# A change to a kernel

A Trainium2 kernel in raw Bass. Each change is traced through the code before it is run; then its result is given, and at the end why.

## The inputs

From the reference program:

~~~python
kernel_name = 'mk_flamingo_gated_d1_seqx_r4_d9bd2f'
~~~

The reference program's inputs, by name, type and shape:

~~~text
x: float32 [4, 1024, 256]
ctx_768: float32 [4, 154, 192]
g_xattn: float32 [1]
g_ffn: float32 [1]
L0_xattn_Wq: float32 [256, 1024]
L0_xattn_Wk: float32 [192, 1024]
L0_xattn_Wv: float32 [192, 1024]
L0_xattn_Wo: float32 [1024, 256]
L0_xattn_bo: float32 [256]
L0_ffn_up: float32 [8, 512, 256]
L0_ffn_gate: float32 [8, 512, 256]
L0_ffn_down: float32 [8, 256, 512]
L0_ffn_router: float32 [8, 256]
L0_ffn_w_up_s: float32 [512, 256]
L0_ffn_w_gate_s: float32 [512, 256]
L0_ffn_w_down_s: float32 [256, 512]
~~~

## The kernel

This version passes the check below. Parts that the changes do not touch are left out, as marked.

~~~python
from contextlib import ExitStack
import concourse.bass as bass
from concourse import mybir
P = 128
ALU = mybir.AluOpType
ACT = mybir.ActivationFunctionType
F32 = mybir.dt.float32
F32R = mybir.dt.float32r
I32 = mybir.dt.int32
BF16 = mybir.dt.bfloat16
AX_X = mybir.AxisListType.X
EPS = 1e-5
TILES = 4
BLK = TILES * P
def first(n):
    return isinstance(n, int) and n == 0
def attention(nc, x, ctxT, g_xattn, Wq, Wk, Wv, Wo, bo, x1_dram, xn2_dram):
    B, Nq, D = x.shape
# ... lines 19 to 23 left out
    NC = D // P
    KP = DC // 2
    PK = 2 * KEYS
    NB = B * Nq // BLK
# ... lines 28 to 31 left out
    with ExitStack() as ctx:
        def sb(name, shape, dt=F32):
            return ctx.enter_context(nc.sbuf_tensor(name, shape, dt))
        def sem(name):
            return ctx.enter_context(nc.semaphore(name))
# ... lines 37 to 51 left out
        xT = [sb(f"xT_{s}", [P, NC, BLK], F32R) for s in ("hi", "lo")]
# ... lines 53 to 55 left out
        tg = sb("tg", [P, 1])
# ... lines 57 to 62 left out
        ps = ctx.enter_context(nc.psum_tensor("ps", [P, 8, 512], F32))
# ... lines 64 to 73 left out
        w_in = [sem(f"w{i}_in") for i in range(5)]
        ident0 = sem("ident0"); ident_done = sem("ident_done"); zeroed = sem("zeroed")
        w_hi = sem("w_hi"); w_lo = sem("w_lo")
        gate_in = sem("gate_in"); tg_done = sem("tg_done"); tbo_done = sem("tbo_done")
        cx_in = sem("cx_in"); cx_hi = sem("cx_hi"); cx_lo = sem("cx_lo")
        kv_done = sem("kv_done"); kv_hi = sem("kv_hi"); kv_lo = sem("kv_lo")
        x_in = sem("x_in"); ln1 = sem("ln1"); xn_done = sem("xn_done"); xb_done = sem("xb_done")
        xt_done = sem("xt_done"); xt_hi = sem("xt_hi"); xt_lo = sem("xt_lo")
        q_done = sem("q_done"); q_hi = sem("q_hi"); q_lo = sem("q_lo")
        s_done = sem("s_done"); max_done = sem("max_done"); exp_done = sem("exp_done")
        rden_done = sem("rden_done"); p_done = sem("p_done")
        t_done = sem("t_done"); pt_hi = sem("pt_hi"); pt_lo = sem("pt_lo")
        pv_done = sem("pv_done"); o_hi = sem("o_hi"); o_lo = sem("o_lo")
        wo_done = sem("wo_done"); x1_done = sem("x1_done"); ln2 = sem("ln2"); xn2_done = sem("xn2_done")
        x1_out = sem("x1_out"); xn2_out = sem("xn2_out")
        chain = sem("chain"); pool_go = sem("pool_go"); dve_go = sem("dve_go")
        xb = x.rearrange("b (k t p) c -> (b k) p t c", t=TILES, p=P)
        x1b = x1_dram.rearrange("(n t p) c -> n p t c", t=TILES, p=P)
        xn2b = xn2_dram.rearrange("(n t p) c -> n p t c", t=TILES, p=P)
# ... lines 93 to 95 left out
        def _(sp):
            def load_ctx(b):
                sp.wait_ge(cx_lo, b + 1)
                sp.dma_start(cx_raw[:, :, 0:KEYS], cxb[b]).then_inc(cx_in, 16)
                sp.dma_start(cx_raw[:, :, KEYS:KEYS + MID], cxb[b, :, :, KA:KEYS]).then_inc(cx_in, 16)
                sp.dma_start(cx_raw[:, :, KEYS + MID:KEYS + P], cxb[b, :, :, 0:MID]).then_inc(cx_in, 16)
            def load_weight(i):
                w, _, p, m, stage = WEIGHTS[i]
                sp.dma_start(stage[0:p].rearrange("p (k n) -> p k n", k=m),
                             w.rearrange("(k p) n -> p k n", p=p)).then_inc(w_in[i], 16)
            sp.sem_inc(cx_lo, 1)
            load_weight(0)
            load_ctx(0)
            sp.dma_start(xw[:, 0], xb[0]).then_inc(x_in, 16)
            sp.dma_start(gate[:, :], g_xattn.rearrange("(a b) -> a b", a=1).broadcast_to([P, 1])).then_inc(gate_in, 16)
            sp.dma_start(tbo[:, :], bo.rearrange("(a b) -> a b", a=1).broadcast_to([P, D])).then_inc(gate_in, 16)
            load_weight(1)
            for i, before in ((2, 1), (3, 2), (4, 4)):
                sp.wait_ge(w_lo, before)
                load_weight(i)
            sp.wait_ge(w_lo, 5)
            def block_io(n, k, more):
                if more:
                    sp.wait_ge(x1_out, 16 * n + 1)
                    sp.dma_start(xw[:, 1 - k], xb[n + 1]).then_inc(x_in, 16)
                sp.wait_ge(x1_done, 4 * n + 8)
                sp.dma_start(x1b[n], xw[:, k]).then_inc(x1_out, 16)
                sp.wait_ge(xn2_done, n + 2)
                sp.dma_start(xn2b[n], xn).then_inc(xn2_out, 16)
            sp.sem_inc(x1_out, 1)
# ... lines 126 to 131 left out
            sp.wait_ge(x1_out, 16 * NB + 1)
            sp.wait_ge(xn2_out, 16 * NB + 1)
        @block.gpsimd
        def _(pool):
            pool.sem_inc(xn2_out, 1)
            pool.sem_inc(xn_done, 1)
            pool.sem_inc(xn2_done, 1)
            pool.memset(ident[:, :], 0.0).then_inc(ident0, 1)
            pool.wait_ge(ident0, 1)
            pool.affine_select(out=ident[:, :], in_=ident[:, :], compare_op=ALU.not_equal, fill=1.0,
                               base=0, pattern=[[-1, P]], channel_multiplier=1).then_inc(ident_done, 1)
# ... lines 143 to 145 left out
            def apply_ln1(n, k):
                pool.wait_ge(ln1, n + 1)
                pool.wait_ge(xn2_out, 16 * (n - 1) + 1 if not first(n) else 1)
                pool.sem_inc(pool_go, 1)
                for t in range(TILES):
                    pool.tensor_scalar(xn[:, t, :], xw[:, k, t, :], sc[0][:, 3, t:t + 1], sc[0][:, 4, t:t + 1],
                                       ALU.mult, ALU.add).then_inc(xn_done, 1)
            def add_bias(n, k):
                pool.wait_ge(xn_done, 4 * n + 5)
                pool.tensor_tensor(xw[:, k], xw[:, k], tbo[:, :].unsqueeze(1).broadcast_to([P, TILES, D]),
                                   ALU.add).then_inc(xb_done, 1)
            def apply_ln2(n, k, last):
# ... lines 158 to 160 left out
                pool.sem_inc(pool_go, 1)
# ... lines 162 to 165 left out
            def normalise(n, p):
                pool.wait_ge(rden_done, 8 * n + p + 1)
                pool.tensor_tensor(prob[:, p % 3].rearrange("p t (h k) -> p (t h) k", h=2),
                                   prob[:, p % 3].rearrange("p t (h k) -> p (t h) k", h=2),
                                   rden[:, p % 3].rearrange("p t h -> p (t h)").unsqueeze(2)
                                   .broadcast_to([P, 2 * TILES, KEYS]), ALU.mult).then_inc(p_done, 1)
# ... lines 172 to 178 left out
            def blk(n, k, last):
                for p in range(3, PAIRS):
                    normalise(n, p)
                    if p == 5 and not last:
                        apply_ln1(n + 1, 1 - k)
                    if p == 6 and not last:
                        add_bias(n + 1, 1 - k)
                if not last:
                    for p in range(3):
                        normalise(n + 1, p)
                apply_ln2(n, k, last)
# ... lines 190 to 195 left out
        def _(act):
            act.sem_inc(exp_done, 4)
            def weight_high(i):
                _, w, p, m, stage = WEIGHTS[i]
                act.wait_ge(w_in[i], 16)
                act.copy(w[0][:, :, :].rearrange("p k n -> p (k n)"), stage[0:p]).then_inc(w_hi, 1)
            def xt_high(n, c):
                act.wait_ge(xt_done, 2 * n + c + 1)
                act.copy(xT[0][:, c, :], ps[:, BQ, :]).then_inc(xt_hi, 1)
            def q_high(n, p):
                act.wait_ge(q_done, 8 * n + p + 1)
                act.copy(qT[0][:, p % 4, :], ps[:, BQ, :]).then_inc(q_hi, 1)
# ... lines 208 to 216 left out
            def pt_high(n, p, c):
                act.wait_ge(t_done, 3 * (8 * n + p) + c + 5)
                act.copy(pT[0][0:CH[c][1], c, :], ps[0:CH[c][1], BT + (3 * p + c) % 2, :]).then_inc(pt_hi, 1)
            def o_high(n, p):
                act.wait_ge(pv_done, 8 * n + p + 1)
                act.copy(oT[0][:, p, :], ps[:, BV, :]).then_inc(o_hi, 1)
            def cx_high(b):
                act.wait_ge(kv_done, 8 * b + 1)
                act.wait_ge(cx_in, 48 * b + 48)
                act.copy(cx[0][:, :, :], cx_raw[:, :, :]).then_inc(cx_hi, 1)
# ... lines 227 to 233 left out
            def v_high(b, j):
                r, c = V_PARTS[j]
                act.wait_ge(kv_done, 8 * b + j + 6)
                act.copy(vst[0][r, :, c], ps[r, BT + j, :].rearrange("p (a d) -> p a d", d=DH)).then_inc(kv_hi, 1)
# ... lines 238 to 270 left out
            def blk(n, b, k, last):
                for p in range(2, PAIRS):
                    step(n, b, k, p, last)
                if last:
                    o_high(n, 7)
                    return
                exps(n + 1, 0, 3)
                o_high(n, 7)
                exps(n + 1, 1, 0)
                q_high(n + 1, 2)
                exps(n + 1, 1, 1)
                q_high(n + 1, 3)
                exps(n + 1, 1, 2)
                if k == 1:
                    for j in range(4):
                        v_high(b + 1, j)
                for p in range(2):
                    step(n + 1, b + k, 1 - k, p, False)
# ... lines 289 to 291 left out
            act.activation(tg[:, :], gate[:, :], ACT.Tanh).then_inc(tg_done, 1)
# ... lines 293 to 318 left out
        def _(dve):
            def low(out, src, hi, done):
                dve.tensor_tensor(out, src, hi.bitcast(F32), ALU.subtract).then_inc(done, 1)
            dve.sem_inc(x1_done, 4)
            dve.sem_inc(o_lo, 1)
            dve.sem_inc(pt_lo, 2)
            def weight_low(i):
                _, w, p, m, stage = WEIGHTS[i]
                dve.wait_ge(w_hi, i + 1)
                low(w[1][:, :, :].rearrange("p k n -> p (k n)"), stage[0:p],
                    w[0][:, :, :].rearrange("p k n -> p (k n)"), w_lo)
# ... lines 330 to 332 left out
            def scale_link(which, base, i, done):
                v, m, s = mv[which][:, :, 1], mv[which][:, :, 0], sc[which]
                dve.wait_ge(chain, base + i + 1)
                step_, kind = divmod(i - 3, 3)
                if i == 0:
                    dve.sem_inc(dve_go, 1)
# ... lines 339 to 409 left out
            def residual(n, k, t):
# ... lines 411 to 413 left out
                dve.scalar_tensor_tensor(xw[:, k, t, :], ps[:, BT + t, 0:D], tg[:, 0:1], xw[:, k, t, :],
                                         ALU.mult, ALU.add).then_inc(x1_done, 1)
# ... lines 416 to 469 left out
            def blk(n, b, k, last):
                for p in range(2, PAIRS):
                    step(n, b, k, p, last)
                if last:
                    o_low(n, 7)
                    for t in range(TILES):
                        residual(n, k, t)
                    dve.sem_inc(chain, STAT)
                    for t in range(TILES):
                        x1_stats(n, k, t)
                    for i in range(LINKS):
                        x1_link(n, i)
                    return
                maxima(n + 1, 1, 0)
                recip(n + 1, 0)
                o_low(n, 7)
                q_low(n + 1, 2)
                residual(n, k, 0)
                maxima(n + 1, 1, 1)
                q_low(n + 1, 3)
                residual(n, k, 1)
                maxima(n + 1, 1, 2)
                residual(n, k, 2)
                maxima(n + 1, 1, 3)
                residual(n, k, 3)
                if k == 1:
                    for j in range(4):
                        v_low(b + 1, j)
                for p in range(2):
                    step(n + 1, b + k, 1 - k, p, False)
# ... lines 500 to 505 left out
            dve.sem_inc(chain, STAT)
            dve.wait_ge(tg_done, 1)
            dve.tensor_scalar(tbo[:, :], tbo[:, :], tg[:, 0:1], None, ALU.mult).then_inc(tbo_done, 1)
# ... lines 509 to 535 left out
        def _(pe):
# ... lines 537 to 557 left out
            def project_q(n, b, k, p):
# ... lines 559 to 566 left out
                mm3(ps[:, BQ, :], [(cut(wq, ALLP, c, slice(p * P, (p + 1) * P)), cut(xT, ALLP, c, ALLP))
                                   for c in range(NC)], True, True).then_inc(q_done, 1)
# ... lines 569 to 668 left out
            def blk(n, b, k, last):
                nxt = (n + 1, b + k, 1 - k)
                for p in range(2, PAIRS):
                    step(n, b, k, p, last)
                values(n, b, k, 7, 1)
                if not last:
                    scores(*nxt, 1, 0)
                values(n, b, k, 7, 2)
                if not last:
                    project_q(*nxt, 2)
                out_proj(n, 0, last)
                for t in range(1, TILES):
                    if not last:
                        scores(*nxt, 1, t)
                    if t == 1 and not last:
                        project_q(*nxt, 3)
                    out_proj(n, t, last)
                if last:
                    return
                if k == 1:
                    for j in range(4):
                        project_v(b + 1, j, n)
                for p in range(2):
                    step(*nxt, p, False)
            pe.sem_inc(kv_done, 1)
            pe.sem_inc(t_done, 4)
# ... lines 695 to 713 left out
            with pe.Fori(0, B - 1) as b:
                blk(2 * b, b, 0, False)
                blk(2 * b + 1, b, 1, False)
            blk(NB - 2, B - 1, 0, False)
            blk(NB - 1, B - 1, 1, True)
def feed_forward(nc, comb, x1_dram, g_ffn, gateT, upT, downT, routerT, gate_sT, up_sT, down_sT, out):
    T, D2 = comb.shape
    D = D2 // 2
    E, _, H = gateT.shape
    NC, HC = D // P, H // P
    NT = T // P
    NB = T // BLK
    ST = NT + E - 1
    SC = ST + 3
    EW = 3 * H * NC
    OOB = float(2 * T)
    assert HC * D == NC * H and NC == 2 and NT * E <= 256 and SC % 2 == 0
    with ExitStack() as outer:
        W = outer.enter_context(nc.sbuf_tensor("W", [P, E * EW], F32))
        Wv = W[:, :].rearrange("p (e w) -> p e w", e=E)
        ident = outer.enter_context(nc.sbuf_tensor("ident2", [P, P], F32))
        tg = outer.enter_context(nc.sbuf_tensor("tg2", [P, 1], F32))
        slot_token = outer.enter_context(nc.sbuf_tensor("slot_token", [P, SC], I32))
        tile_expert = outer.enter_context(nc.sbuf_tensor("tile_expert", [P, SC], I32))
        shared_and_route(nc, comb, x1_dram, g_ffn, gateT, upT, downT, routerT, gate_sT, up_sT, down_sT,
                         Wv, ident, tg, slot_token, tile_expert, OOB)
        routed_experts(nc, comb, W, ident, tg, slot_token, tile_expert, out, E, EW, H, T, ST)
def shared_and_route(nc, comb, x1_dram, g_ffn, gateT, upT, downT, routerT, gate_sT, up_sT, down_sT,
                     Wv, ident, tg, slot_token, tile_expert, OOB):
    T, D = comb.shape[0], comb.shape[1] // 2
    E, _, H = gateT.shape
    NC, HC, NT, NB = D // P, H // P, T // P, T // BLK
    SC = slot_token.shape[1]
    with ExitStack() as ctx:
        def sb(name, shape, dt=F32):
            return ctx.enter_context(nc.sbuf_tensor(name, shape, dt))
        def sem(name):
            return ctx.enter_context(nc.semaphore(name))
        xT = sb("xT_all", [P, NC, T])
        wg = [sb(f"wg_{s}", [P, NC, H], F32R) for s in ("hi", "lo")]
        wu = [sb(f"wu_{s}", [P, NC, H], F32R) for s in ("hi", "lo")]
        wd = [sb(f"wd_{s}", [P, HC, D], F32R) for s in ("hi", "lo")]
        xs = [sb(f"xs_{s}", [P, 2, NC, BLK], F32R) for s in ("hi", "lo")]
# ... lines 757 to 765 stand in the diff
        stage = Wv[:, E - 1, :]
        rT = sb("rT", [P, NC, E])
        rTs = [sb(f"rT_{s}", [P, NC, E], F32R) for s in ("hi", "lo")]
        gate = sb("gate2", [P, 1])
        before = sb("before", [P, P], BF16)
        ones = sb("ones", [P, P], BF16)
        count = sb("count", [P, P])
        upto = sb("upto", [P, E, E])
        token1 = sb("token1", [P, 1])
        desc = sb("desc", [P, E])
        c128 = sb("c128", [P, NT])
# ... lines 777 to 785 stand in the diff
        first = sb("first", [P, E])
        slot = sb("slot", [P, NT])
        sloti = sb("sloti", [P, 3, NT], I32)
        slotf = sb("slotf", [P, 2, NT])
# ... lines 790 to 800 stand in the diff
        h_hi = sem("h_hi"); h_lo = sem("h_lo"); y_done = sem("y_done"); base_done = sem("base_done")
        x1_in = [sem(f"x1_in{k}") for k in range(2)]; base_out = [sem(f"base_out{k}") for k in range(2)]; go = sem("go2"); routed = sem("routed")
        xn2b = comb[:, 0:D].rearrange("(n t p) c -> n p t c", t=TILES, p=P)
# ... lines 804 to 815 stand in the diff
            with sp.Fori(0, NB // 2 - 1) as i:
                for k in range(2):
                    sp.wait_ge(xt_ps, 4 * i + 2 * k + 2)
                    sp.dma_start(xl[:, k], xn2b[2 * i + k + 2]).then_inc(xl_in[k], 16)
            def base_io(i, k, more):
                sp.wait_ge(base_done, 8 * i + 4 * k + 8)
                sp.dma_start(baseb[2 * i + k], base[:, k]).then_inc(base_out[k], 16)
# ... lines 823 to 831 stand in the diff
            for k in range(2):
                base_io(NB // 2 - 1, k, False)
            for k in range(2):
# ... lines 835 to 841 stand in the diff
            pool.memset(upto[:, :, :], 1.0).then_inc(go, 1)
            pool.memset(ones[:, :], 1.0).then_inc(consts, 1)
            pool.memset(onehot[:, :, :], 0.0).then_inc(consts, 1)
            pool.iota(count[:, :], pattern=[[1, P]], base=0, channel_multiplier=0,
                      allow_small_or_imprecise_dtypes=True).then_inc(consts, 1)
            pool.iota(token1[:, :], pattern=[[0, 1]], base=1, channel_multiplier=1,
                      allow_small_or_imprecise_dtypes=True).then_inc(consts, 1)
            pool.wait_ge(go, 3)
            pool.affine_select(out=ident[:, :], in_=ident[:, :], compare_op=ALU.not_equal, fill=1.0,
                               base=0, pattern=[[-1, P]], channel_multiplier=1).then_inc(consts, 1)
            pool.affine_select(out=before[:, :], in_=before[:, :], compare_op=ALU.is_gt, fill=0.0,
# ... lines 853 to 873 stand in the diff
                                   ALU.subtract).then_inc(h_lo, 1)
            with pool.Fori(0, NB) as n:
                for j in range(HC):
                    h_low(n, j)
            pool.wait_ge(w_in, 16 * 3 * E)
        @block.scalar
# ... lines 880 to 895 stand in the diff
                act.wait_ge(gu_done, 4 * n + j + 1)
                act.activation(sg[:, j % 2, :], ps[:, 2 * (j % 2), :], ACT.Silu).then_inc(silu_done, 1)
# ... lines 898 to 907 stand in the diff
            def blk(n, k, last):
                silu(n, 2)
                high(n, 2)
                if not last:
                    x_high(n + 1, 1 - k)
                silu(n, 3)
                high(n, 3)
                if not last:
# ... lines 916 to 922 stand in the diff
            blk(NB - 1, 1, True)
        @block.vector
        def _(dve):
            links = [0]
            def link(i):
                links[0] += 1
                i.then_inc(link_s, 1)
                dve.wait_ge(link_s, links[0])
            dve.sem_inc(base_done, 4)
            dve.wait_ge(rt_in, 16)
# ... lines 933 to 953 stand in the diff
            link(dve.tensor_scalar(c128[:, :], count[:, 0:NT], float(P), None, ALU.mult))
            dve.wait_ge(logits, 1)
            lg = ps[:, LOG, 0:NT * E].rearrange("p (i e) -> p i e", e=E)
            def bc(ap, axis, shape):
                return ap.unsqueeze(axis).broadcast_to(shape)
            link(dve.tensor_reduce(top[:, :], lg, AX_X, ALU.max))
            link(dve.tensor_tensor(pick[:, :, :], lg, bc(top[:, :], 2, [P, NT, E]), ALU.is_equal))
            link(dve.tensor_tensor(pick[:, :, :], pick[:, :, :], bc(desc[:, :], 1, [P, NT, E]), ALU.mult))
# ... lines 962 to 971 stand in the diff
            link(dve.tensor_reduce(end[:, :], prod[:, :, :], AX_X, ALU.add))
            link(dve.tensor_tensor(first[:, :], end[:, :], tiles_of[:, :], ALU.subtract))
            link(dve.tensor_tensor(cmp[:, :, :], bc(count[:, 0:SC], 2, [P, SC, E]), bc(end[:, :], 1, [P, SC, E]),
# ... lines 975 to 980 stand in the diff
            link(dve.tensor_reduce(slot[:, :], pick[:, :, :], AX_X, ALU.add))
            link(dve.tensor_copy(sloti[:, 0, :], slot[:, :]))
# ... lines 983 to 1017 stand in the diff
                if not last:
                    x_low(n + 1, 1 - k)
                gated(n, 3)
                if not last:
                    gated(n + 1, 0)
# ... lines 1023 to 1029 stand in the diff
            blk(NB // 2 - 1, 1, True)
        @block.tensor
        def _(pe):
            def mm3(out, parts, first, last):
                n = 3 * len(parts)
                i = 0
                for a, b in parts:
                    for u, v in ((a[0], b[0]), (a[0], b[1]), (a[1], b[0])):
                        r = pe.matmul(out, u, v, start=first and i == 0, stop=last and i == n - 1)
                        i += 1
                return r
            def transposes(i, k):
                pe.wait_ge(xl_in[k], 16 * i + 16)
                for c in range(NC):
                    for t in range(TILES):
                        r = pe.transpose(ps[:, 2 * k + c, t * P:(t + 1) * P], xl[:, k, t, c * P:(c + 1) * P],
                                         ident[:, :])
# ... lines 1047 to 1052 stand in the diff
                             for c in range(NC)], True, True)
                return r
            def gate_up(n, k, j):
                if j == 0:
                    pe.wait_ge(xs_lo, 2 * NB + n + 1)
                for m, w in enumerate((wg, wu)):
                    r = mm3(ps[:, 2 * (j % 2) + m, :],
                            [([v[:, c, j * P:(j + 1) * P] for v in w], [v[:, k, c, :] for v in xs])
                             for c in range(NC)], True, True)
                r.then_inc(gu_done, 1)
            def down(n, j):
                pe.wait_ge(h_lo, 4 * n + j + 3)
                for t in range(TILES):
                    if j == 0:
                        pe.wait_ge(base_done, 4 * n + t + 1)
                    r = mm3(ps[:, 4 + t, 0:D], [([v[:, j, t * P:(t + 1) * P] for v in hT], [v[:, j, :] for v in wd])],
                            j == 0, j == HC - 1)
                    if j == HC - 1:
                        r.then_inc(y_done, 1)
            pe.wait_ge(consts, 7)
            pe.wait_ge(rt_lo, 1)
            transposes(0, 0)
            with pe.Fori(0, NB // 2 - 1) as i:
                transposes(i, 1)
                block_logits(i, 0)
                transposes(i + 1, 0)
                block_logits(i, 1)
# ... lines 1080 to 1086 stand in the diff
                      start=True, stop=False)
            for i in range(NT):
                r = pe.matmul(ps[:, RANK, (i + 1) * E:(NT + 1) * E].rearrange("p (i e) -> p i e", e=E), ones[:, :],
                              onehot[:, i, :].unsqueeze(1).broadcast_to([P, NT - i, E]),
# ... lines 1091 to 1103 stand in the diff
                gate_up(n, k, 3)
                down(n, 2)
                if not last:
                    pe.wait_ge(h_done, 4 * n + 3)
                    gate_up(n + 1, 1 - k, 0)
                down(n, 3)
# ... lines 1110 to 1116 stand in the diff
            blk(NB - 1, 1, True)
def routed_experts(nc, comb, W, ident, tg, slot_token, tile_expert, out, E, EW, H, T, ST):
    D = comb.shape[1] // 2
    NC, HC = D // P, H // P
    RING = LOOP = 4
    assert (ST - 3) % LOOP == 0
    with ExitStack() as ctx:
        def sb(name, shape, dt=F32):
            return ctx.enter_context(nc.sbuf_tensor(name, shape, dt))
        def sem(name):
            return ctx.enter_context(nc.semaphore(name))
        rows = [sb(f"rows{i}", [P, 2 * D]) for i in range(RING)]
        gidx = [sb(f"gidx{i}", [P, 1], I32) for i in range(2)]
        sidx = [sb(f"sidx{i}", [P, 1], I32) for i in range(2)]
        xT = sb("xT3", [P, 2, NC * P])
        sg = sb("sg3", [P, 2, H])
        h = sb("h3", [P, 2, H])
        hT = sb("hT3", [P, 2, HC * P])
        og = [sb(f"og{i}", [P, D]) for i in range(2)]
        ps = ctx.enter_context(nc.psum_tensor("ps3", [P, 8, 512], F32))
        XB, HB, YB = 4, 5, 6
        cleared = sem("cleared")
        g_idx = sem("g_idx"); s_idx = sem("s_idx"); issue = sem("issue")
        rows_in = [sem(f"rows_in{i}") for i in range(RING)]
        out_sent = [sem(f"out_sent{i}") for i in range(2)]
        xt_ps = sem("xt3_ps"); xt_sb = sem("xt3_sb"); gate_done = sem("gate3"); up_done = sem("up3"); silu_done = sem("silu3")
        h_done = sem("h3_done"); ht_ps = sem("ht3_ps"); ht_sb = sem("ht3_sb"); y_done = sem("y3")
        og_done = sem("og3")
        block = ctx.enter_context(nc.Block())
        def steps(eng, step):
            step(0, 1)
            step(0, 2)
            with eng.Fori(0, (ST - 3) // LOOP) as j:
# ... lines 1150 to 1152 left out
        def _(pool):
            last_token = pool.to_reg(T - 1)
            def gather(j, r):
# ... lines 1156 to 1159 left out
                if r >= 2:
                    pool.wait_ge(rows_in[(r - 2) % RING], 16 * (j * (LOOP // RING) + (r - 2) // RING + 1))
                    pool.sem_inc(issue, 1)
                pool.tensor_copy(gidx[r % 2][:, :], slot_token[:, bass.ds(col, 1)]).then_inc(g_idx, 1)
                pool.wait_ge(g_idx, i + 1)
                pool.sem_inc(issue, 1)
                pool.indirect_dma_start(rows[r % RING][:, :], None, comb,
                                        bass.IndirectOffsetOnAxis(gidx[r % 2][:, 0:1], 0),
                                        bounds_check=last_token, oob_is_err=False).then_inc(rows_in[r % RING], 16)
            def scatter(j, r):
                i = j * LOOP + r
                col = i if isinstance(i, int) else pool.snap(i)
                if r >= 2:
                    pool.wait_ge(out_sent[r % 2], 16 * (j * (LOOP // 2) + r // 2))
                    pool.sem_inc(issue, 1)
                pool.tensor_copy(sidx[r % 2][:, :], slot_token[:, bass.ds(col, 1)]).then_inc(s_idx, 1)
                pool.wait_ge(s_idx, i + 1)
                pool.wait_ge(og_done, i + 1)
                pool.sem_inc(issue, 1)
                pool.indirect_dma_start(out, bass.IndirectOffsetOnAxis(sidx[r % 2][:, 0:1], 0), og[r % 2][:, :],
# ... lines 1180 to 1194 left out
        def _(act):
            def rows_out(j, r):
                act.wait_ge(xt_ps, j * LOOP + r + 1)
                act.copy(xT[:, r % 2, :], ps[:, XB, 0:NC * P]).then_inc(xt_sb, 1)
            def silu(j, r):
                i = j * LOOP + r
                act.wait_ge(gate_done, i + 1)
                if r >= 2:
                    act.wait_ge(h_done, i - 1)
                act.activation(sg[:, r % 2, :], ps[:, 2 * (r % 2), :], ACT.Silu).then_inc(silu_done, 1)
# ... lines 1205 to 1211 left out
        def _(dve):
            def step(j, r):
                i = j * LOOP + r - 1
                r = r - 1
                dve.wait_ge(silu_done, i + 1)
                dve.wait_ge(up_done, i + 1)
                dve.tensor_tensor(h[:, r % 2, :], ps[:, 2 * (r % 2) + 1, :], sg[:, r % 2, :], ALU.mult)\
                   .then_inc(h_done, 1)
# ... lines 1220 to 1223 left out
                dve.wait_ge(y_done, i + 1)
                dve.scalar_tensor_tensor(og[r % 2][:, :], ps[:, YB + r % 2, 0:D], tg[:, 0:1],
                                         rows[r % RING][:, D:2 * D], ALU.mult, ALU.add).then_inc(og_done, 1)
# ... lines 1227 to 1229 left out
        def _(pe):
            def transposes(j, r):
# ... lines 1232 to 1235 left out
                for c in range(NC):
                    k = pe.transpose(ps[:, XB, c * P:(c + 1) * P], rows[r % RING][:, c * P:(c + 1) * P], ident[:, :])
                k.then_inc(xt_ps, 1)
            def expert_at(i):
                e = pe.value_load(tile_expert[0:1, bass.ds(i, 1)], min_val=0, max_val=E - 1)
                return pe.snap(e * EW)
            def product(j, r, m, at, done):
                for c in range(NC):
                    k = pe.matmul(ps[:, 2 * (r % 2) + m, :], xT[:, r % 2, c * P:(c + 1) * P],
                                  W[:, bass.ds(at + (2 * c + m) * H, H)], start=c == 0, stop=c == NC - 1)
                k.then_inc(done, 1)
            def h_transposes(j, r):
                i = j * LOOP + r
                pe.wait_ge(h_done, i + 1)
# ... lines 1250 to 1254 left out
            def down(j, r):
# ... lines 1256 to 1263 left out
                k.then_inc(y_done, 1)
            def step(j, r):
# ... lines 1266 to 1268 left out
                if r >= 2:
                    pe.wait_ge(h_done, i - 1)
# ... lines 1271 to 1282 left out
def program(nc, ins, out, tokens, dim):
    comb = nc.dram_tensor("comb_dram", (tokens, 2 * dim), F32).ap()
# ... lines 1285 to 1314 left out
~~~

## The check

Each version is built for the chip and then run in the instruction-level simulator with its race detector on. The run must end, and the outputs must be finite and agree with the reference within bounds. A version can fail by a data race, a semaphore race, a deadlock, NaN or inf, wrong values, a read of memory that it has not written, or a refusal by the build. The simulator fills memory that was never written with NaN and refuses most reads of bytes that still belong to an earlier tile.

## Change 1, to the kernel above

~~~diff
--- before.py
+++ after.py
@@ -757,9 +757,11 @@
         hT = [sb(f"hT_{s}", [P, HC, BLK], F32R) for s in ("hi", "lo")]
         work = sb("work", [P, 4096])
         xl = work[:, 0:2048].rearrange("p (a t c) -> p a t c", a=2, t=TILES)
-        row1 = work[:, 0:2048].bitcast(BF16).rearrange("p (i r) -> p i r", i=NT)
-        col1 = work[:, 2048:2048 + NT * SC // 2].bitcast(BF16).rearrange("p (i a) -> p i a", i=NT)
-        colv = work[:, 2048 + NT * SC // 2:2048 + 3 * NT * SC // 2].bitcast(BF16).rearrange("p (i w) -> p i w", i=NT)
+        hot = Wv[:, E - 2:E, :].rearrange("p e w -> p (e w)")
+        HOT = [0, NT * P // 2, (NT * P + NT * SC) // 2, (NT * P + 3 * NT * SC) // 2]
+        row1 = hot[:, HOT[0]:HOT[1]].bitcast(BF16).rearrange("p (i r) -> p i r", i=NT)
+        col1 = hot[:, HOT[1]:HOT[2]].bitcast(BF16).rearrange("p (i a) -> p i a", i=NT)
+        colv = hot[:, HOT[2]:HOT[3]].bitcast(BF16).rearrange("p (i w) -> p i w", i=NT)
         base = work[:, 0:2048].rearrange("p (a t c) -> p a t c", a=2, t=TILES)
         sg = work[:, 2048:3072].rearrange("p (a c) -> p a c", a=2)
         hf = work[:, 3072:4096].rearrange("p (a c) -> p a c", a=2)
@@ -777,9 +779,9 @@
         top = sb("top", [P, NT])
         pick = sb("pick", [P, NT, E])
         onehot = sb("onehot", [P, NT + 1, E], BF16)
-        many = sb("many", [P, E])
-        cmp = work[:, 0:SC * E].rearrange("p (a e) -> p a e", e=E)
-        cmpn = work[:, 512:512 + E * NT].rearrange("p (e i) -> p e i", e=E)
+        cmp = hot[:, HOT[3]:HOT[3] + SC * E].rearrange("p (a e) -> p a e", e=E)
+        cmpn = hot[:, HOT[3] + SC * E:HOT[3] + (SC + NT) * E].rearrange("p (e i) -> p e i", e=E)
+        ranks = sb("ranks", [P, (NT + 1) * E])
         tiles_of = sb("tiles_of", [P, E])
         prod = sb("prod", [P, E, E])
         end = sb("end", [P, E])
@@ -790,11 +792,12 @@
         tab = sb("tab", [P, 4, SC])
         et = sb("et", [P, SC])
         ps = ctx.enter_context(nc.psum_tensor("ps2", [P, 8, 512], F32))
-        LOG, RANK, TAB = 6, 7, 5
+        LOG, RANK, TAB = 6, 7, 0
         sh_in = sem("sh_in"); rt_in = sem("rt_in"); rt_lo = sem("rt_lo"); g_in = sem("g_in"); consts = sem("consts")
         sh_hi = sem("sh_hi"); sh_lo = sem("sh_lo"); w_in = sem("w_in")
-        xl_in = [sem(f"xl_in{k}") for k in range(2)]; xt_ps = sem("xt_ps"); x_sum = sem("x_sum")
+        xl_in = [sem(f"xl_in{k}") for k in range(2)]; xt_ps = sem("xt_ps"); x_kept = sem("x_kept")
         logits = sem("logits"); onehot_done = sem("onehot_done"); rank_done = sem("rank_done")
+        rank_read = sem("rank_read"); table_read = sem("table_read")
         place_done = sem("place_done"); table_done = sem("table_done"); tg_done = sem("tg2_done")
         link_s = sem("link2"); xs_hi = sem("xs_hi"); xs_lo = sem("xs_lo")
         gu_done = sem("gu_done"); silu_done = sem("silu_done"); h_done = sem("h_done")
@@ -804,12 +807,18 @@
         baseb = comb[:, D:2 * D].rearrange("(n t p) c -> n p t c", t=TILES, p=P)
         x1b = x1_dram.rearrange("(n t p) c -> n p t c", t=TILES, p=P)
         block = ctx.enter_context(nc.Block())
+        def load_expert(eng, e):
+            for j, w in enumerate((gateT, upT)):
+                eng.dma_start(Wv[:, e, 0:2 * NC * H].rearrange("p (k j h) -> p k j h", k=NC, j=2)[:, :, j, :],
+                              w[e].rearrange("(k p) h -> p k h", p=P)).then_inc(w_in, 16)
+            eng.dma_start(Wv[:, e, 2 * NC * H:3 * NC * H].rearrange("p (k c) -> p k c", k=HC),
+                          downT[e].rearrange("(k p) c -> p k c", p=P)).then_inc(w_in, 16)
         @block.sync
         def _(sp):
+            sp.dma_start(xl[:, 0], xn2b[0]).then_inc(xl_in[0], 16)
             sp.dma_start(rT[:, :, :], routerT.rearrange("(k p) e -> p k e", p=P)).then_inc(rt_in, 16)
+            sp.dma_start(xl[:, 1], xn2b[1]).then_inc(xl_in[1], 16)
             sp.dma_start(gate[:, :], g_ffn.rearrange("(a b) -> a b", a=1).broadcast_to([P, 1])).then_inc(g_in, 16)
-            sp.dma_start(xl[:, 0], xn2b[0]).then_inc(xl_in[0], 16)
-            sp.dma_start(xl[:, 1], xn2b[1]).then_inc(xl_in[1], 16)
             for j, w in enumerate((gate_sT, up_sT, down_sT)):
                 sp.dma_start(stage[:, j * 1024:(j + 1) * 1024].rearrange("p (k n) -> p k n", n=w.shape[1]),
                              w.rearrange("(k p) n -> p k n", p=P)).then_inc(sh_in, 16)
@@ -823,9 +832,12 @@
                 if more:
                     sp.wait_ge(base_out[k], 16 * i + 16)
                     sp.dma_start(base[:, k], x1b[2 * i + k + 2]).then_inc(x1_in[k], 16)
-            sp.wait_ge(table_done, 1)
+            sp.wait_ge(xt_ps, 2 * NB)
             for k in range(2):
                 sp.dma_start(base[:, k], x1b[k]).then_inc(x1_in[k], 16)
+            sp.wait_ge(table_done, 1)
+            for e in (E - 2, E - 1):
+                load_expert(sp, e)
             with sp.Fori(0, NB // 2 - 1) as i:
                 base_io(i, 0, True)
                 base_io(i, 1, True)
@@ -835,7 +847,6 @@
                 sp.wait_ge(base_out[k], 16 * (NB // 2))
         @block.gpsimd
         def _(pool):
-            pool.sem_inc(x_sum, 2)
             pool.sem_inc(h_lo, 2)
             pool.memset(ident[:, :], 0.0).then_inc(go, 1)
             pool.memset(before[:, :], 1.0).then_inc(go, 1)
@@ -853,21 +864,8 @@
                                base=0, pattern=[[1, P]], channel_multiplier=-1).then_inc(consts, 1)
             pool.affine_select(out=upto[:, :, :], in_=upto[:, :, :], compare_op=ALU.is_ge, fill=0.0,
                                base=0, pattern=[[1, E], [-1, E]], channel_multiplier=0).then_inc(consts, 1)
-            def load_expert(e):
-                for j, w in enumerate((gateT, upT)):
-                    pool.dma_start(Wv[:, e, 0:2 * NC * H].rearrange("p (k j h) -> p k j h", k=NC, j=2)[:, :, j, :],
-                                   w[e].rearrange("(k p) h -> p k h", p=P)).then_inc(w_in, 16)
-                pool.dma_start(Wv[:, e, 2 * NC * H:3 * NC * H].rearrange("p (k c) -> p k c", k=HC),
-                               downT[e].rearrange("(k p) c -> p k c", p=P)).then_inc(w_in, 16)
-            for e in range(E - 1):
-                load_expert(e)
-            with pool.Fori(0, NB // 2) as i:
-                for k in range(2):
-                    pool.wait_ge(xs_lo, 4 * i + 2 * k + 2)
-                    pool.tensor_tensor(xT[:, :, bass.ds(i * (2 * BLK) + k * BLK, BLK)], xs[0][:, k].bitcast(F32),
-                                       xs[1][:, k].bitcast(F32), ALU.add).then_inc(x_sum, 1)
-            pool.wait_ge(sh_lo, 3)
-            load_expert(E - 1)
+            for e in range(E - 2):
+                load_expert(pool, e)
             def h_low(n, j):
                 pool.wait_ge(h_hi, 4 * n + j + 1)
                 pool.tensor_tensor(hT[1][:, j, :], hf[:, j % 2, :], hT[0][:, j, :].bitcast(F32),
@@ -880,16 +878,23 @@
         def _(act):
             act.wait_ge(g_in, 16)
             act.activation(tg[:, :], gate[:, :], ACT.Tanh).then_inc(tg_done, 1)
-            with act.Fori(0, NB // 2) as i:
-                for k in range(2):
-                    act.wait_ge(x_sum, 2 * i + k + 1)
-                    for c in range(NC):
-                        act.wait_ge(xt_ps, 4 * i + 2 * k + c + 1)
-                        act.copy(xs[0][:, k, c, :], ps[:, 2 * k + c, :]).then_inc(xs_hi, 1)
-            for j, w in enumerate((wg, wu, wd)):
+            def rows_high(i, k):
+                for c in range(NC):
+                    act.wait_ge(xt_ps, 4 * i + 2 * k + c + 1)
+                    if c == 0:
+                        act.copy(xT[:, 0, bass.ds(i * (2 * BLK) + k * BLK, BLK)], ps[:, 2 * k, :]).then_inc(x_kept, 1)
+                    act.copy(xs[0][:, k, c, :], ps[:, 2 * k + c, :]).then_inc(xs_hi, 1)
+            def weight_high(j):
+                w = (wg, wu, wd)[j]
                 act.wait_ge(sh_in, 48)
                 act.copy(w[0][:, :, :].rearrange("p k n -> p (k n)"), stage[:, j * 1024:(j + 1) * 1024])\
                    .then_inc(sh_hi, 1)
+            with act.Fori(0, NB // 2 - 1) as i:
+                for k in range(2):
+                    rows_high(i, k)
+            for k in range(2):
+                rows_high(NB // 2 - 1, k)
+                weight_high(k)
             def x_high(n, k):
                 act.copy(xs[0][:, k], xT[:, :, bass.ds(n * BLK, BLK)]).then_inc(xs_hi, 1)
             def silu(n, j):
@@ -898,10 +903,10 @@
             def high(n, j):
                 act.wait_ge(h_done, 4 * n + j + 1)
                 act.copy(hT[0][:, j, :], hf[:, j % 2, :]).then_inc(h_hi, 1)
-            act.wait_ge(x_sum, NB + 2)
+            act.wait_ge(x_kept, 2 * NB)
             act.wait_ge(logits, 1)
             x_high(0, 0)
-            act.wait_ge(table_done, 1)
+            weight_high(2)
             for j in range(2):
                 silu(0, j)
                 high(0, j)
@@ -916,7 +921,9 @@
                     for j in range(2):
                         silu(n + 1, j)
                         high(n + 1, j)
-            with act.Fori(0, NB // 2 - 1) as i:
+            blk(0, 0, False)
+            blk(1, 1, False)
+            with act.Fori(1, NB // 2 - 1) as i:
                 blk(2 * i, 0, False)
                 blk(2 * i + 1, 1, False)
             blk(NB - 2, 0, False)
@@ -933,21 +940,40 @@
             link(dve.tensor_copy(rTs[0][:, :, :], rT[:, :, :]))
             dve.tensor_tensor(rTs[1][:, :, :], rT[:, :, :], rTs[0][:, :, :].bitcast(F32), ALU.subtract)\
                .then_inc(rt_lo, 1)
-            with dve.Fori(0, NB // 2) as i:
-                for k in range(2):
-                    for c in range(NC):
-                        dve.wait_ge(xs_hi, 4 * i + 2 * k + c + 1)
-                        dve.tensor_tensor(xs[1][:, k, c, :], ps[:, 2 * k + c, :], xs[0][:, k, c, :].bitcast(F32),
-                                          ALU.subtract).then_inc(xs_lo, 1)
-            for j, w in enumerate((wg, wu, wd)):
+            def rows_low(i, k):
+                for c in range(NC):
+                    dve.wait_ge(xs_hi, 4 * i + 2 * k + c + 1)
+                    dve.tensor_tensor(xs[1][:, k, c, :], ps[:, 2 * k + c, :], xs[0][:, k, c, :].bitcast(F32),
+                                      ALU.subtract).then_inc(xs_lo, 1)
+                dve.tensor_copy(xT[:, 1, bass.ds(i * (2 * BLK) + k * BLK, BLK)], ps[:, 2 * k + 1, :])\
+                   .then_inc(x_kept, 1)
+            def weight_low(j):
+                w = (wg, wu, wd)[j]
                 dve.wait_ge(sh_hi, j + 1)
                 dve.tensor_tensor(w[1][:, :, :].rearrange("p k n -> p (k n)"), stage[:, j * 1024:(j + 1) * 1024],
                                   w[0][:, :, :].rearrange("p k n -> p (k n)").bitcast(F32),
                                   ALU.subtract).then_inc(sh_lo, 1)
+            with dve.Fori(0, NB // 2 - 1) as i:
+                for k in range(2):
+                    rows_low(i, k)
+            for k in range(2):
+                rows_low(NB // 2 - 1, k)
+                weight_low(k)
             def x_low(n, k):
                 dve.wait_ge(xs_hi, n + 2 * NB + 1)
                 dve.tensor_tensor(xs[1][:, k], xT[:, :, bass.ds(n * BLK, BLK)], xs[0][:, k].bitcast(F32),
                                   ALU.subtract).then_inc(xs_lo, 1)
+            def gated(n, j):
+                dve.wait_ge(h_lo, 4 * n + j + 1)
+                dve.wait_ge(silu_done, 4 * n + j + 1)
+                dve.tensor_tensor(hf[:, j % 2, :], ps[:, 2 * (j % 2) + 1, :], sg[:, j % 2, :],
+                                  ALU.mult).then_inc(h_done, 1)
+            def add_base(n, i, k):
+                dve.wait_ge(x1_in[k], 16 * i + 16)
+                for t in range(TILES):
+                    dve.wait_ge(y_done, 4 * n + t + 1)
+                    dve.scalar_tensor_tensor(base[:, k, t, :], ps[:, 4 + t, 0:D], tg[:, 0:1], base[:, k, t, :],
+                                             ALU.mult, ALU.add).then_inc(base_done, 1)
             x_low(0, 0)
             dve.wait_ge(consts, 7)
             link(dve.tensor_scalar(desc[:, :], count[:, 0:E], -1.0, float(E), ALU.mult, ALU.add))
@@ -962,10 +988,16 @@
             link(dve.tensor_reduce(top[:, :], pick[:, :, :], AX_X, ALU.max))
             dve.tensor_tensor(onehot[:, 0:NT, :], pick[:, :, :], bc(top[:, :], 2, [P, NT, E]), ALU.is_equal)\
                .then_inc(onehot_done, 1)
+            weight_low(2)
+            dve.wait_ge(tg_done, 1)
+            gated(0, 0)
             dve.wait_ge(rank_done, 1)
-            rank = ps[:, RANK, 0:NT * E].rearrange("p (i e) -> p i e", e=E)
-            link(dve.tensor_copy(many[:, :], ps[:, RANK, NT * E:NT * E + E]))
-            link(dve.tensor_tensor(cmpn[:, :, :], bc(c128[:, :], 1, [P, E, NT]), bc(many[:, :], 2, [P, E, NT]),
+            dve.tensor_copy(ranks[:, :], ps[:, RANK, 0:(NT + 1) * E]).then_inc(rank_read, 1)
+            gated(0, 1)
+            dve.wait_ge(rank_read, 1)
+            rank = ranks[:, 0:NT * E].rearrange("p (i e) -> p i e", e=E)
+            many = ranks[:, NT * E:(NT + 1) * E]
+            link(dve.tensor_tensor(cmpn[:, :, :], bc(c128[:, :], 1, [P, E, NT]), bc(many, 2, [P, E, NT]),
                                    ALU.is_lt))
             link(dve.tensor_reduce(tiles_of[:, :], cmpn[:, :, :], AX_X, ALU.add))
             link(dve.tensor_tensor(prod[:, :, :], upto[:, :, :], bc(tiles_of[:, :], 1, [P, E, E]), ALU.mult))
@@ -975,6 +1007,8 @@
                                    ALU.is_ge))
             link(dve.tensor_reduce(et[:, :], cmp[:, :, :], AX_X, ALU.add))
             dve.tensor_scalar(tile_expert[:, :], et[:, :], float(E - 1), None, ALU.min).then_inc(routed, 1)
+            gated(0, 2)
+            x_low(1, 1)
             link(dve.scalar_tensor_tensor(pick[:, :, :], bc(first[:, :], 1, [P, NT, E]), float(P), rank,
                                           ALU.mult, ALU.add))
             link(dve.tensor_tensor(pick[:, :, :], pick[:, :, :], onehot[:, 0:NT, :], ALU.mult))
@@ -983,35 +1017,26 @@
             link(dve.tensor_scalar(sloti[:, 1, :], sloti[:, 0, :], P - 1, None, ALU.bitwise_and))
             link(dve.tensor_scalar(sloti[:, 2, :], sloti[:, 0, :], 7, None, ALU.logical_shift_right))
             link(dve.tensor_copy(slotf[:, :, :], sloti[:, 1:3, :]))
+            gated(0, 3)
             dve.tensor_tensor(row1, bc(count[:, :], 1, [P, NT, P]), bc(slotf[:, 0, :], 2, [P, NT, P]),
                               ALU.is_equal).then_inc(place_done, 1)
+            gated(1, 0)
             link(dve.tensor_tensor(col1, bc(count[:, 0:SC], 1, [P, NT, SC]), bc(slotf[:, 1, :], 2, [P, NT, SC]),
                                    ALU.is_equal))
             dve.tensor_scalar(colv[:, :, 0:SC], col1, token1[:, 0:1], None, ALU.mult).then_inc(place_done, 1)
             dve.tensor_tensor(colv[:, :, SC:2 * SC], col1, bc(count[:, 0:NT], 2, [P, NT, SC]), ALU.mult)\
                .then_inc(place_done, 1)
+            add_base(0, 0, 0)
+            gated(1, 1)
             dve.wait_ge(table_done, 1)
             link(dve.tensor_copy(tab[:, 0, :], ps[:, TAB, 0:SC]))
-            link(dve.scalar_tensor_tensor(tab[:, 1, :], ps[:, TAB, SC:2 * SC], float(P), tab[:, 0, :],
-                                          ALU.mult, ALU.add))
+            dve.scalar_tensor_tensor(tab[:, 1, :], ps[:, TAB, SC:2 * SC], float(P), tab[:, 0, :],
+                                     ALU.mult, ALU.add).then_inc(table_read, 1)
+            dve.wait_ge(table_read, 1)
             link(dve.tensor_scalar(tab[:, 2, :], tab[:, 0, :], 0.0, OOB, ALU.is_equal, ALU.mult))
             dve.scalar_tensor_tensor(slot_token[:, :], tab[:, 1, :], -1.0, tab[:, 2, :], ALU.add, ALU.add)\
                .then_inc(routed, 1)
             dve.wait_ge(routed, 2)
-            def gated(n, j):
-                dve.wait_ge(h_lo, 4 * n + j + 1)
-                dve.wait_ge(silu_done, 4 * n + j + 1)
-                dve.tensor_tensor(hf[:, j % 2, :], ps[:, 2 * (j % 2) + 1, :], sg[:, j % 2, :],
-                                  ALU.mult).then_inc(h_done, 1)
-            def add_base(n, i, k):
-                dve.wait_ge(x1_in[k], 16 * i + 16)
-                for t in range(TILES):
-                    dve.wait_ge(y_done, 4 * n + t + 1)
-                    dve.scalar_tensor_tensor(base[:, k, t, :], ps[:, 4 + t, 0:D], tg[:, 0:1], base[:, k, t, :],
-                                             ALU.mult, ALU.add).then_inc(base_done, 1)
-            dve.wait_ge(tg_done, 1)
-            for j in range(2):
-                gated(0, j)
             def blk(i, k, last):
                 n = 2 * i + k
                 gated(n, 2)
@@ -1023,7 +1048,8 @@
                 add_base(n, i, k)
                 if not last:
                     gated(n + 1, 1)
-            with dve.Fori(0, NB // 2 - 1) as i:
+            blk(0, 1, False)
+            with dve.Fori(1, NB // 2 - 1) as i:
                 blk(i, 0, False)
                 blk(i, 1, False)
             blk(NB // 2 - 1, 0, False)
@@ -1047,6 +1073,7 @@
                     r.then_inc(xt_ps, 1)
             def block_logits(i, k):
                 pe.wait_ge(xs_lo, 4 * i + 2 * k + 2)
+                pe.wait_ge(x_kept, 4 * i + 2 * k + 2)
                 for t in range(TILES):
                     r = mm3(ps[:, LOG, bass.ds(i * (2 * TILES * E) + (k * TILES + t) * E, E)],
                             [([w[:, k, c, t * P:(t + 1) * P] for w in xs], [w[:, c, :] for w in rTs])
@@ -1080,7 +1107,7 @@
             transposes(NB // 2 - 1, 1)
             block_logits(NB // 2 - 1, 0)
             block_logits(NB // 2 - 1, 1).then_inc(logits, 1)
-            pe.wait_ge(sh_lo, 3)
+            pe.wait_ge(sh_lo, 2)
             gate_up(0, 0, 0)
             pe.wait_ge(onehot_done, 1)
             pe.matmul(ps[:, RANK, 0:(NT + 1) * E], before[:, :], onehot[:, :, :].rearrange("p i e -> p (i e)"),
@@ -1091,13 +1118,20 @@
                               start=False, stop=i == NT - 1)
             r.then_inc(rank_done, 1)
             gate_up(0, 0, 1)
-            pe.wait_ge(place_done, 3)
-            for i in range(NT):
-                r = pe.matmul(ps[:, TAB, 0:2 * SC], row1[:, i, :], colv[:, i, :], start=i == 0, stop=i == NT - 1)
-            r.then_inc(table_done, 1)
-            def blk(n, k, last):
+            pe.wait_ge(sh_lo, 3)
+            pe.wait_ge(rank_read, 1)
+            def slot_table():
+                pe.wait_ge(place_done, 3)
+                for i in range(NT):
+                    r = pe.matmul(ps[:, TAB, 0:2 * SC], row1[:, i, :], colv[:, i, :], start=i == 0,
+                                  stop=i == NT - 1)
+                r.then_inc(table_done, 1)
+                pe.wait_ge(table_read, 1)
+            def blk(n, k, last, table=False):
                 down(n, 0)
                 pe.wait_ge(h_done, 4 * n + 1)
+                if table:
+                    slot_table()
                 gate_up(n, k, 2)
                 down(n, 1)
                 pe.wait_ge(h_done, 4 * n + 2)
@@ -1110,7 +1144,9 @@
                 if not last:
                     pe.wait_ge(h_done, 4 * n + 4)
                     gate_up(n + 1, 1 - k, 1)
-            with pe.Fori(0, NB // 2 - 1) as i:
+            blk(0, 0, False)
+            blk(1, 1, False, table=True)
+            with pe.Fori(1, NB // 2 - 1) as i:
                 blk(2 * i, 0, False)
                 blk(2 * i + 1, 1, False)
             blk(NB - 2, 0, False)
~~~

### Trace

1. Hunks in order, no judgement.
- row1, col1 and colv move from `work` to `hot = Wv[:, E - 2:E, :]`; cmp and cmpn also move there, `many` goes and `ranks` arrives.
- TAB goes from bank 5 to bank 0; x_sum becomes x_kept; rank_read and table_read are new.
- `load_expert` becomes shared. SP reorders its first loads, fills base after `xt_ps, 2 * NB`, and loads the last two experts after table_done.
- Pool drops its rebuild of xT and loads E-2 experts.
- ACT: `rows_high` writes xT half 0, weight_high is split up, and block pair 0 is peeled.
- DVE: `rows_low` writes xT half 1; gated, x_low and add_base are interleaved with the routing chain.
- PE: block_logits also waits on x_kept; sh_lo is waited at 2 then 3; slot_table sits in blk(1).

2. Sizes. The old `row1` rearranged 2048 floats as i=NT with P bf16 each, so NT = 32, T = 4096 and NB = 8. The other asserts fit E = 8, with SC = 42 and EW = 3072. HOT = [0, 2048, 2720, 4064]; cmp occupies 4064..4400 and cmpn 4400..4656 of 6144 words. `stage = Wv[:, E - 1, :]` occupies hot 3072..6144, with parts at 3072, 4096 and 5120.
Does routing scratch destroy staged weights? colv, cmp and cmpn touch parts 0 and 1 only. weight_low(0) and weight_low(1) stand earlier on DVE, with DVE's own `link_s` waits between them and the scratch writes, and each comes after `dve.wait_ge(sh_hi, j + 1)`, so ACT has read those parts too. Part 2 begins at 5120, past cmpn's end at 4656. Closed.

3. Last two experts. `sp.wait_ge(table_done, 1)` precedes them. PE raises table_done after its row1 and colv reads, and it first waited for `place_done, 3` and `sh_lo, 3`. The earlier DVE uses and the staged part 2 reads are therefore over. Pool's final `w_in, 16 * 3 * E` needs 384: 18 DMAs from Pool and 6 from SP give 24 × 16 = 384, and the wait is for the whole total. Closed.

4. base over xl. Both are work[:, 0:2048]. transposes raises xt_ps once per c, hence 16 over 8 blocks, equal to `2 * NB`. The last xl read precedes the base write. sg and hf use words 2048..4096, which no longer hold col1 or colv. Closed.

5. PSUM bank 0 for the table. blk(1) waits `h_done, 5`, raised by gated(1,0) after silu(1,0) read bank 0. slot_table then writes bank 0, and `pe.wait_ge(table_read, 1)` holds gate_up(1,1,2) until DVE has read it. Bank 7 holds the ranks until `rank_read`, which PE awaits before down writes 4+t. The logits in bank 6 are read before onehot_done. Closed.

6. Possible deadlock at the table. PE reaches slot_table after down(1,0), needing h_lo 7 = 2 + 5 (gated(1,0) done) and base_done 5..8 = 4 + 4 (add_base(0) done). DVE issues both before `dve.wait_ge(table_done, 1)`. gated(1,1) needs silu(1,1), fed by gate_up(1,1,1) at the end of blk(0), and h_lo 6 = 2 + 4. x_low(1,1) needs xs_hi 18, which ACT raises after high(0,2), fed by gated(0,2). No cycle.

7. New ACT and DVE operands. ACT copies a PSUM bank to SBUF, and so does DVE; the subtract has one PSUM input. Within a block ACT reads bank 2k twice before raising xs_hi, and DVE follows on it; DVE's extra copy of bank 2k+1 follows its subtract, which waited for ACT's read of that bank. Within a block there is no ACT/DVE bank collision. `ranks` adds 33 × 8 × 4 = 1056 bytes, less 32 for `many`; small.

8. x_kept. ACT: `act.copy(xT[:, 0, ...], ps[:, 2 * k, :]).then_inc(x_kept, 1)`. DVE: `dve.tensor_copy(xT[:, 1, ...], ps[:, 2 * k + 1, :])` with `.then_inc(x_kept, 1)`. PE: `pe.wait_ge(x_kept, 4 * i + 2 * k + 2)`.
For block 0 the wait is at 2, meant as one ACT plus one DVE increment. Can ACT supply both? PE issues transposes(0,0), then transposes(0,1), before block_logits(0,0). ACT in rows_high(0,1) needs only `xt_ps, 3`, from transposes(0,1). It waits on nothing from DVE. ACT's sequence is keep(0), hi c0, hi c1, keep(1), so x_kept can read 2 with DVE's copy of block 0 still to come.

9. Does the neighbouring wait hide this? `xs_lo, 2` covers DVE's two subtracts of block 0 only; the tensor_copy is issued after them and raises another semaphore. DVE subtracts c1 after ACT's hi c1, at the very time ACT runs keep(1), so this interleaving is the natural one.
After the wait PE does block_logits(0,0), then transposes(1,0), which write banks 0 and 1. That is gated otherwise by `xl_in[0], 32`, whose DMA waits only for xt_ps 2. Nothing else orders it behind DVE's read of bank 1, which the Trainium skill treats as a bank collision when the two coincide.

10. Later trips. At block 1 the wait is 4; transposes(1,0) has already been issued, so ACT may have given 3 (blocks 0, 1, 2) and DVE 1. Again 4 is met without DVE's copy of block 1. The same ambiguity lasts to the last pair. Only ACT's own `x_kept, 2 * NB` is a full total and sound.

11. Weighing. Scratch aliasing, the table bank and the cross-engine chain all close. The x_kept wait has two unordered incrementing engines and an intermediate threshold that either set of increments can meet; it is reached at the first block. The PSUM overwrite of bank 1 is the consequence, and it comes later, at transposes(1,0). The forecast is a semaphore race on x_kept, with a data race on PSUM bank 1 as the second possibility.

Verdict before the run: it fails with a semaphore race (chance of passing: 8 in 100).

### Result

The version failed with a semaphore race.

~~~text
SemaphoreRace: PE (I-8958) waits for semaphore $160 x_kept >= 2, which can be met by Activation (I-6261) (incremented it to 2) and also by DVE (I-6464) (incremented it to 3): on hardware the wait may pass after either.
~~~

## Trying a fix

Step 8 of the trace found it: Activation's I-6261 and DVE's I-6464 can each complete PE's count `x_kept >= 2`. Each engine needs its own semaphore, so that PE counts both copies of a block; step 10's later thresholds are cured likewise.

~~~diff
--- before.py
+++ after.py
@@ -796,5 +796,5 @@
         sh_in = sem("sh_in"); rt_in = sem("rt_in"); rt_lo = sem("rt_lo"); g_in = sem("g_in"); consts = sem("consts")
         sh_hi = sem("sh_hi"); sh_lo = sem("sh_lo"); w_in = sem("w_in")
-        xl_in = [sem(f"xl_in{k}") for k in range(2)]; xt_ps = sem("xt_ps"); x_kept = sem("x_kept")
+        xl_in = [sem(f"xl_in{k}") for k in range(2)]; xt_ps = sem("xt_ps"); x_kept = sem("x_kept"); x_kept_dve = sem("x_kept_dve")
         logits = sem("logits"); onehot_done = sem("onehot_done"); rank_done = sem("rank_done")
         rank_read = sem("rank_read"); table_read = sem("table_read")
@@ -904,5 +904,6 @@
                 act.wait_ge(h_done, 4 * n + j + 1)
                 act.copy(hT[0][:, j, :], hf[:, j % 2, :]).then_inc(h_hi, 1)
-            act.wait_ge(x_kept, 2 * NB)
+            act.wait_ge(x_kept, NB)
+            act.wait_ge(x_kept_dve, NB)
             act.wait_ge(logits, 1)
             x_high(0, 0)
@@ -947,5 +948,5 @@
                                       ALU.subtract).then_inc(xs_lo, 1)
                 dve.tensor_copy(xT[:, 1, bass.ds(i * (2 * BLK) + k * BLK, BLK)], ps[:, 2 * k + 1, :])\
-                   .then_inc(x_kept, 1)
+                   .then_inc(x_kept_dve, 1)
             def weight_low(j):
                 w = (wg, wu, wd)[j]
@@ -1074,5 +1075,6 @@
             def block_logits(i, k):
                 pe.wait_ge(xs_lo, 4 * i + 2 * k + 2)
-                pe.wait_ge(x_kept, 4 * i + 2 * k + 2)
+                pe.wait_ge(x_kept, 2 * i + k + 1)
+                pe.wait_ge(x_kept_dve, 2 * i + k + 1)
                 for t in range(TILES):
                     r = mm3(ps[:, LOG, bass.ds(i * (2 * TILES * E) + (k * TILES + t) * E, E)],
~~~

Each semaphore now has one incrementing engine and rises once per block, so `2 * i + k + 1` names exactly one copy, and the NB waits on ACT cover both halves of `xT`. PE then overwrites a bank only after both copies. No wait gains a new dependency that could form a cycle. One more semaphore is used. A second fault in the interleaved routing chain could still show, since the run stopped early. Chance of passing: 84 in 100.

The patched version stopped with an error in the simulator.

~~~text
RuntimeError: Attempt to update semaphore #156 w_in but it's being used by a software dma
~~~

### A second try, on top of the first

The x_kept race is gone; the run now reaches a fault that it hid. Semaphore #156 `w_in` is updated while a software DMA uses it. `load_expert(pool, e)` issues its DMAs from Pool, which is the software path as the Trainium skill's DMA page puts it, and six experts give 18 increments of 16. Change 1 added `load_expert(sp, e)` for `E - 2` and `E - 1` after `table_done`, so six hardware DMAs from SP raise that same `w_in`. Step 3 of the trace checked only that 18 + 6 transfers make 384; the total was right, but the semaphore cannot be shared by the two kinds. SP's loads need their own semaphore, and Pool must wait for 288 on one and 96 on the other. Returning the loads to Pool would undo the change's purpose.

~~~diff
--- before.py
+++ after.py
@@ -797,4 +797,5 @@
         sh_hi = sem("sh_hi"); sh_lo = sem("sh_lo"); w_in = sem("w_in")
         xl_in = [sem(f"xl_in{k}") for k in range(2)]; xt_ps = sem("xt_ps"); x_kept = sem("x_kept"); x_kept_dve = sem("x_kept_dve")
+        w_tail = sem("w_tail")
         logits = sem("logits"); onehot_done = sem("onehot_done"); rank_done = sem("rank_done")
         rank_read = sem("rank_read"); table_read = sem("table_read")
@@ -808,10 +809,10 @@
         x1b = x1_dram.rearrange("(n t p) c -> n p t c", t=TILES, p=P)
         block = ctx.enter_context(nc.Block())
-        def load_expert(eng, e):
+        def load_expert(eng, e, done):
             for j, w in enumerate((gateT, upT)):
                 eng.dma_start(Wv[:, e, 0:2 * NC * H].rearrange("p (k j h) -> p k j h", k=NC, j=2)[:, :, j, :],
-                              w[e].rearrange("(k p) h -> p k h", p=P)).then_inc(w_in, 16)
+                              w[e].rearrange("(k p) h -> p k h", p=P)).then_inc(done, 16)
             eng.dma_start(Wv[:, e, 2 * NC * H:3 * NC * H].rearrange("p (k c) -> p k c", k=HC),
-                          downT[e].rearrange("(k p) c -> p k c", p=P)).then_inc(w_in, 16)
+                          downT[e].rearrange("(k p) c -> p k c", p=P)).then_inc(done, 16)
         @block.sync
         def _(sp):
@@ -838,5 +839,5 @@
             sp.wait_ge(table_done, 1)
             for e in (E - 2, E - 1):
-                load_expert(sp, e)
+                load_expert(sp, e, w_tail)
             with sp.Fori(0, NB // 2 - 1) as i:
                 base_io(i, 0, True)
@@ -866,5 +867,5 @@
                                base=0, pattern=[[1, E], [-1, E]], channel_multiplier=0).then_inc(consts, 1)
             for e in range(E - 2):
-                load_expert(pool, e)
+                load_expert(pool, e, w_in)
             def h_low(n, j):
                 pool.wait_ge(h_hi, 4 * n + j + 1)
@@ -874,5 +875,6 @@
                 for j in range(HC):
                     h_low(n, j)
-            pool.wait_ge(w_in, 16 * 3 * E)
+            pool.wait_ge(w_in, 16 * 3 * (E - 2))
+            pool.wait_ge(w_tail, 16 * 3 * 2)
         @block.scalar
         def _(act):
~~~

`w_in` is now raised by Pool's software DMAs alone and `w_tail` by SP's alone, and both final waits are whole totals, 288 and 96, so neither can pass before its transfers land. Pool still ends the phase only when all eight experts are in `W`. The steps that follow these loads may not have run yet, so a race or a wrong value there remains possible. Chance of passing: 85 in 100.

The patched version passed the check.

The pass confirms both repairs together; neither was tested alone after the second try, and the patched version was not run on a chip. It cures both faults and gives up no part of the change. PE's new wait on ACT's `x_kept` is redundant: `xs_lo` already follows that copy. The second try's "six experts", "18", "384", "288" and "all eight experts" rest on E = 8, which the printed input shapes give (`L0_ffn_gate: float32 [8, 512, 256]`).

## Why change 1 failed

An increment that a wait did not count, but that is large enough to meet it in a counted one's place, is safe only when it is ordered after the wait or after the increments that the wait counted; DVE's is ordered after neither. Before the change, DVE's only reads of the transposed rows in PSUM were the subtracts that `xs_lo` counts, and `x_sum` was raised by Pool alone.

The second fault's rule comes from the simulator's refusal: while a software DMA uses a semaphore, SP's DMAs may not update it, even if the final wait is for the whole total. Before the change Pool issued every expert load.

A chip could be harmed by the first fault (not run): `transposes(1, 0)` writes bank 1, and nothing then orders it behind DVE's read, so the copy can get later rows or collide.

The trace in hindsight. The forecast was right, and step 8 decided it. Step 10 has one false claim: "Only ACT's own `x_kept, 2 * NB` is a full total and sound". PE's last wait, `block_logits(NB // 2 - 1, 1)`, is 4 × 3 + 2 + 2 = 16, also the full total; the wait before it, 14, is ambiguous as 8 + 6. Step 2's asserts alone do not settle E = 8, since E = 4 fits the printed asserts too; the printed input shapes do, and step 3's 384 and step 7's 1056 bytes rest on them. Step 3 closed `w_in` by its total alone and missed that Pool and SP may not share it; the second run refused it. Step 9's bank 1 overwrite is the consequence of the first fault; in the patched version PE's wait on `x_kept_dve` prevents it. The pass supports the other closures of steps 2 to 7 in the simulator only.

To carry over. When a change lets two engines raise one semaphore, test each intermediate threshold for whether one engine, running a block ahead, can reach it without the other; an increment that the wait did not count, but that is large enough to meet it in a counted one's place, must be ordered after the wait or after the increments that it counted. Where neither holds, wait for the full total or give each engine its own semaphore. Where one of the two raises it by software DMA, the simulator refuses the sharing even for the full total: give each its own.
